# Start-up and first-pair schedule of a hand-synchronised Strassen AdaLN-FFN kernel: buffer for the fourth partial sum, weight-sum splits, first-tile sums and a next-pair load

A Trainium2 kernel in raw Bass, reviewed for correctness before it was run.

## The reference

~~~python
import numpy as np
import jax
import jax.numpy as jnp
def _softmax(x, axis=-1):
    return jax.nn.softmax(x, axis=axis)
def _gelu(x):
    return jax.nn.gelu(x, approximate=True)
def _silu(x):
    return jax.nn.silu(x)
def _sigmoid(x):
    return jax.nn.sigmoid(x)
def _layernorm(x, axis=-1, eps=1e-05):
    m = jnp.mean(x, axis=axis, keepdims=True)
    v = jnp.var(x, axis=axis, keepdims=True)
    return (x - m) / jnp.sqrt(v + eps)
def _scatter_add(tgt, idx, src, axis=0):
    return tgt.at[idx].add(src)
def _segment_sum(src, seg, n):
    return jax.ops.segment_sum(src, seg, n)
kernel_name = 'mk_adaln_ffn_d1_seqx_r2_4e7306'
def setup_inputs(seed: int=0):
    np.random.seed(seed)
    _w = jnp.asarray
    def _rec_inputs():
        import jax
        import jax.numpy as jnp
        _rk = jax.random.key(seed)
        x = -8.015e-05 + 0.9999 * jax.random.normal(jax.random.fold_in(_rk, 1), (16, 512, 1024), jnp.float32)
        _lenS = 512 - jax.random.randint(jax.random.fold_in(_rk, 7), (16,), 0, max(1, 512 // 4) + 1, jnp.int32)
        _lenS2 = 512 - jax.random.randint(jax.random.fold_in(_rk, 8), (16,), 0, max(1, 512 // 4) + 1, jnp.int32)
        cond_1024 = 0.00191187 + 0.999416 * jax.random.normal(jax.random.fold_in(_rk, 11), (16, 512), jnp.float32)
        return (x, cond_1024)
    x, cond_1024 = _rec_inputs()
    def _L0_cond_setup():
        import jax, jax.numpy as jnp
        import numpy as np
        B, N, V_DIM, Q_DIM = (128, 100, 1024, 512)
        key = jax.random.key(seed)
        k1, k2, k3, k4 = jax.random.split(key, 4)
        v = jax.random.normal(k1, (B, N, V_DIM), dtype=jnp.float32)
        q = jax.random.normal(k2, (B, Q_DIM), dtype=jnp.float32)
        W3 = jax.random.normal(k3, (Q_DIM, V_DIM), dtype=jnp.float32) * (1.0 / np.sqrt(Q_DIM))
        b3 = jnp.zeros((V_DIM,), dtype=jnp.float32)
        W2 = jax.random.normal(k4, (V_DIM, V_DIM), dtype=jnp.float32) * (1.0 / np.sqrt(V_DIM))
        b2 = jnp.zeros((V_DIM,), dtype=jnp.float32)
        return {'v': v, 'q': q, 'W3': W3, 'b3': b3, 'W2': W2, 'b2': b2}
    _L0_cond_all = _L0_cond_setup()
    _L0_cond_in = {k: v for k, v in _L0_cond_all.items() if k in ('W3', 'b3', 'W2', 'b2')}
    del _L0_cond_all
    def _L0_ffn_setup():
        import jax, jax.numpy as jnp
        import numpy as np
        B, S, D, E, R, TOP_K = (4, 2048, 1024, 6, 16, 2)
        key = jax.random.key(seed)
        ks = jax.random.split(key, 9)
        scale = 0.02
        return {'x': jax.random.normal(ks[0], (B, S, D), dtype=jnp.float32), 'W_base': jax.random.normal(ks[1], (D, D), dtype=jnp.float32) * scale, 'b_base': jax.random.normal(ks[2], (D,), dtype=jnp.float32) * scale, 'A_s': jax.random.normal(ks[3], (D, R), dtype=jnp.float32) * scale, 'B_s': jax.random.normal(ks[4], (R, D), dtype=jnp.float32) * scale, 'A_r': jax.random.normal(ks[5], (E, D, R), dtype=jnp.float32) * scale, 'B_r': jax.random.normal(ks[6], (E, R, D), dtype=jnp.float32) * scale, 'W_router': jax.random.normal(ks[7], (D, E), dtype=jnp.float32) * scale, 'b_router': jax.random.normal(ks[8], (E,), dtype=jnp.float32) * scale}
    _L0_ffn_all = _L0_ffn_setup()
    _L0_ffn_in = {k: v for k, v in _L0_ffn_all.items() if k in ('W_base', 'b_base', 'A_s', 'B_s', 'A_r', 'B_r', 'W_router', 'b_router')}
    del _L0_ffn_all
    return {'x': x, 'cond_1024': cond_1024, 'L0_cond_W3': _L0_cond_in['W3'], 'L0_cond_b3': _L0_cond_in['b3'], 'L0_cond_W2': _L0_cond_in['W2'], 'L0_cond_b2': _L0_cond_in['b2'], 'L0_ffn_W_base': _L0_ffn_in['W_base'], 'L0_ffn_b_base': _L0_ffn_in['b_base'], 'L0_ffn_A_s': _L0_ffn_in['A_s'], 'L0_ffn_B_s': _L0_ffn_in['B_s'], 'L0_ffn_A_r': _L0_ffn_in['A_r'], 'L0_ffn_B_r': _L0_ffn_in['B_r'], 'L0_ffn_W_router': _L0_ffn_in['W_router'], 'L0_ffn_b_router': _L0_ffn_in['b_router']}
def reference(x, cond_1024, L0_cond_W3, L0_cond_b3, L0_cond_W2, L0_cond_b2, L0_ffn_W_base, L0_ffn_b_base, L0_ffn_A_s, L0_ffn_B_s, L0_ffn_A_r, L0_ffn_B_r, L0_ffn_W_router, L0_ffn_b_router):
    import jax
    import jax.numpy as jnp
    def _L0_cond_ref(v, q, W3, b3, W2, b2):
        import jax, jax.numpy as jnp
        import numpy as np
        B, N, V_DIM, Q_DIM = (128, 100, 1024, 512)
        q_emb = jax.nn.relu(q @ W3 + b3)
        n = v.shape[1]
        v_sum = jnp.sum(v, axis=1, keepdims=True)
        x = (n * v + v_sum) * q_emb[:, None, :]
        return jax.nn.relu(x @ W2 + b2)
    def _L0_ffn_ref(x, W_base, b_base, A_s, B_s, A_r, B_r, W_router, b_router):
        import jax, jax.numpy as jnp
        import numpy as np
        B, S, D, E, R, TOP_K = (4, 2048, 1024, 6, 16, 2)
        base_out = jax.lax.stop_gradient(jnp.einsum('bsd,df->bsf', x, W_base) + b_base)
        shared_out = jnp.einsum('bsr,rf->bsf', jnp.einsum('bsd,dr->bsr', x, A_s), B_s)
        gates = jax.nn.softmax(jnp.einsum('bsd,de->bse', x, W_router) + b_router, axis=-1)
        topk_w, topk_i = jax.lax.top_k(gates, TOP_K)
        w_per_e = jnp.sum(topk_w[..., None] * jax.nn.one_hot(topk_i, E, dtype=x.dtype), axis=2)
        h = jnp.einsum('bsd,edr->bser', x, A_r)
        hw = h * w_per_e[..., None]
        routed_out = jnp.einsum('bser,erf->bsf', hw, B_r)
        return base_out + shared_out + routed_out
    x = x + _L0_ffn_ref(_L0_cond_ref(x, cond_1024, L0_cond_W3, L0_cond_b3, L0_cond_W2, L0_cond_b2), L0_ffn_W_base, L0_ffn_b_base, L0_ffn_A_s, L0_ffn_B_s, L0_ffn_A_r, L0_ffn_B_r, L0_ffn_W_router, L0_ffn_b_router)
    return x
_drawn_inputs = setup_inputs
def setup_inputs(seed=0):
    import zlib
    import numpy as np
    out = dict(_drawn_inputs(seed))
    spreads = {'L0_cond_b3': (0.0, 0.1), 'L0_cond_b2': (0.0, 2.0)}
    factors = {'L0_ffn_b_base': 200.0, 'L0_ffn_b_router': 200.0}
    for name, (base, spread) in spreads.items():
        noise = np.random.default_rng([zlib.crc32(name.encode()), seed]).standard_normal(out[name].shape)
        drawn = base * np.exp(spread * noise) if base else spread * noise
        out[name] = jnp.asarray(drawn.astype(out[name].dtype))
    for name, factor in factors.items():
        out[name] = (out[name] * factor).astype(out[name].dtype)
    return out
~~~

## The kernel before

This version passed the check below.

Parts that the change does not touch are left out, as marked.

~~~python
from contextlib import ExitStack
import concourse.bass as bass
from concourse import mybir
F32 = mybir.dt.float32
F32R = mybir.dt.float32r
ALU = mybir.AluOpType
ACT = mybir.ActivationFunctionType
AX = mybir.AxisListType
P = 128
NPROD = 7
H = 4
G11, G22, G12, G21 = range(4)
ONTO = (2, 3, 4, 6)
BATCH_OF = {G11: 0, G21: 0, G12: 1, G22: 1}
HALF_OF = {G11: 0, G21: 1, G12: 0, G22: 1}
C11, C12, C22, C21 = range(4)
GB, GA = range(2)
Q11, Q12, Q21, Q22 = range(4)
def adaln_ffn(nc, xT, condT, w3, b3, w2, b2, wbase, bbase, acat, bcat, brouter, outT, E, R):
    NB, K, _, T = xT.shape
    NP = NB // 2
    D = K * P
    QK = condT.shape[1]
    AC = P
    assert E + (E + 1) * R <= AC
    TT = T // P
    HALF = K // 2
    OPS = NPROD * H
    LAST = NP - 1
    ALL = 2 * NP
    y_dram = nc.dram_tensor("y_scratch", (NB, K, P, T), F32, kind="Internal").ap()
    hw_dram = nc.dram_tensor("hw_scratch", (NB, AC, T), F32, kind="Internal").ap()
    logits_dram = nc.dram_tensor("logits_scratch", (NB, E, T), F32, kind="Internal").ap()
    gates_dram = nc.dram_tensor("gates_scratch", (NB, E, T), F32, kind="Internal").ap()
    with ExitStack() as ctx:
        def sb(name, shape, dt=F32, stack=ctx):
            return stack.enter_context(nc.sbuf_tensor(name, shape, dt))
        def sem(name):
            return ctx.enter_context(nc.semaphore(name))
# ... lines 40 to 121 left out
        ps = ctx.enter_context(nc.psum_tensor("ps", [P, 8, T], F32))
        Z_BANK = 4
        H_BANK = {GA: 6, GB: 7}
        Q_BANK, QT_BANK, WARM_BANK = 4, 6, 0
# ... lines 126 to 133 left out
        q_turned = sem("q_turned")
        q_biased = sem("q_biased")
        q_ready = sem("q_ready")
        first_hi_done = sem("first_hi_done")
        w2_hi_done = sem("w2_hi_done")
        s4_hi_done = sem("s4_hi_done")
        s3_hi_done = sem("s3_hi_done")
        a22_hi_done = sem("a22_hi_done")
        w2_lo_done = sem("w2_lo_done")
        s_hi_done = sem("s_hi_done")
        s1_made = sem("s1_made")
        s2_made = sem("s2_made")
        s4_made = sem("s4_made")
        s3_made = sem("s3_made")
        const_step = sem("const_step")
        grow_set = sem("grow_set")
        x_loaded = [sem(f"x_loaded{t}") for t in range(4 * H)]
        first_sum = sem("first_sum")
        later_sums = sem("later_sums")
        first_mean = sem("first_mean")
        first_x1 = sem("first_x1")
        x_scaled = {q: sem(f"x_scaled{q}") for q in (G11, G22, G21)}
        shift_made = [sem(f"shift_made{q}") for q in ("a1", "b2", "t1", "a2")]
        shift2_made = sem("shift2_made")
        t1_made = sem("t1_made")
        t2_made = sem("t2_made")
        t3_made = sem("t3_made")
        t4_made = sem("t4_made")
# ... lines 162 to 216 left out
        def slot(g, n, k):
            return H * ((g + n) % 2) + k
        def op_no(g, n, k):
            return OPS * g + H * n + k + 1
        def used_no(g, n, k):
# ... lines 222 to 237 left out
        STEPS = 10
        WB_ORDER = (0, 1, 3, 2, 4, 5, 6)
# ... lines 240 to 242 left out
        def _(sp):
# ... lines 244 to 246 left out
            def load_y(p, q, k):
# ... lines 248 to 255 left out
                sp.dma_start(src[:, tile(q, k), :], y_dram[2 * p + BATCH_OF[q], H * HALF_OF[q] + k]
                             ).then_inc(x_loaded[tile(q, k)], 16)
            def load_next(i, q, k):
                if i < LAST:
                    load_x(i + 1, q, k)
                else:
                    load_y(0, q, k)
            def load_w3(h):
                for k in range(QK):
                    sp.dma_start(w3_raw[:, h, k], w3[h, k]).then_inc(w3_loaded[h * QK + k], 16)
            def load_w2(q, raw, k):
                sp.dma_start(raw[:, k, :], w2[q // 2, H * (q % 2) + k]).then_inc(w2_loaded[H * min(q, Q21) + k], 16)
            def load_quadrant(out, q, done):
                first = K * (q // 2) + H * (q % 2)
# ... lines 270 to 321 left out
            def pair(i):
# ... lines 323 to 331 left out
                    if i > 0:
                        if j == 0:
                            store_logits(i - 1, GA)
                        elif j == 1:
                            load_logits(i - 1, GA)
                        elif j == 2:
                            store_gates(i - 1, GB)
                if last:
                    load_quadrant(wl_raw[:, 1], Q12, wl_loaded[1])
                for k in range(H):
                    sp.wait_ge(lo_done, op_no(i, 3, k))
                    load_next(i, G12, k)
                    if k == 1 and i > 0:
                        load_grow(i - 1, GB)
                if last:
                    sp.wait_ge(bank_done, group_no(i, 2, H - 1))
                    load_quadrant(wl_raw[:, 2], Q21, wl_loaded[2])
                    load_quadrant(wh_raw[:, 2], Q22, wh_loaded[2])
                for k in range(H):
                    sp.wait_ge(lo_done, op_no(i, 4, k))
                    load_next(i, G22, k)
                if i > 0:
# ... lines 354 to 358 left out
                for k in range(H):
                    sp.wait_ge(lo_done, op_no(i, 5, k))
                    load_next(i, G11, k)
                    if k == 0 and i > 0:
# ... lines 363 to 371 left out
                    load_quadrant(wl_raw[:, 4], Q12, wl_loaded[4])
                for k in range(H):
                    sp.wait_ge(lo_done, op_no(i, 6, k))
                    load_next(i, G21, k)
                    if k == 0 and i > 0:
                        store_hw(i - 1, GA)
                    if k > 0:
                        sp.wait_ge(c22_done, four(i, k - 1))
                        sp.dma_start(y_dram[2 * i + 1, H + k - 1], buf3[:, k - 1, :]).then_inc(buf3_stored[k - 1], 16)
                sp.wait_ge(c22_done, four(i, H - 1))
                sp.dma_start(y_dram[2 * i + 1, K - 1], buf3[:, H - 1, :]).then_inc(buf3_stored[H - 1], 16)
                if last:
                    sp.wait_ge(bank_done, group_no(i, 5, H - 1))
                    load_quadrant(wl_raw[:, 5], Q11, wl_loaded[5])
                    load_quadrant(wh_raw[:, 5], Q21, wh_loaded[5])
                for j in range(H):
                    sp.wait_ge(c21_done, four(i, j))
                    sp.dma_start(y_dram[2 * i, H + j], buf2[:, j, :]).then_inc(buf2_stored[j], 16)
            for i in range(NP):
                pair(i)
            def load_ha(p):
# ... lines 393 to 411 left out
            def pair2(p):
# ... lines 413 to 428 left out
                for k in range(H):
                    sp.wait_ge(lo_done, op_no(g, 3, k))
                    sp.dma_start(src[:, tile(G12, k), :], xT[2 * p, k]).then_inc(x_loaded[tile(G12, k)], 16)
                    if k == 1 and p == 0:
                        store_gates(LAST, GB)
# ... lines 434 to 437 left out
                for k in range(H):
                    sp.wait_ge(lo_done, op_no(g, 4, k))
                    sp.dma_start(src[:, tile(G22, k), :], xT[2 * p, H + k]).then_inc(x_loaded[tile(G22, k)], 16)
                for j in range(H):
                    sp.wait_ge(c11_out, four(p, j))
                    sp.dma_start(outT[2 * p, j], buf1[:, j, :]).then_inc(buf1_stored[j], 16)
                    sp.dma_start(src[:, tile(G12, j), :], xT[2 * p + 1, H + j]).then_inc(x_loaded[tile(G12, j)], 16)
                for j in range(H):
                    sp.wait_ge(buf1_stored[j], 16 * (2 * g + 1))
# ... lines 447 to 449 left out
                if more:
                    for k in range(H):
                        sp.wait_ge(lo_done, op_no(g, 5, k))
                        load_y(p + 1, G11, k)
                    if p == 0:
# ... lines 455 to 529 left out
        def _(act):
            def x_scale(i, q, k):
                t = tile(q, k)
                act.wait_ge(x_loaded[t], 16 * (i + 1))
                if i == 0:
                    act.wait_ge(q_ready, 1 + HALF_OF[q])
                nc.scalar.activation(src[:, t, :], src[:, t, :], ACT.Identity,
                                     scale=qn[:, H * HALF_OF[q] + k, 2 * i + BATCH_OF[q]:2 * i + BATCH_OF[q] + 1],
                                     accum_out=vsum[:, t:t + 1]).then_inc(x_scaled[q], 1)
            def free(g, n, k):
                if k < H - 1:
# ... lines 541 to 543 left out
            def high(g, n, k, first=False):
# ... lines 545 to 561 left out
                else:
                    act.wait_ge(x_loaded[t], loads(g, q))
                    func = ACT.Copy if n == 0 else ACT.Relu
                if not first:
                    free(g, n, k)
                if shifted:
                    nc.scalar.activation(act_hi[:, slot(g, n, k), :], source[:, t, :], ACT.Identity,
                                         bias=shift[:, t:t + 1]).then_inc(hi_done, 1)
                else:
                    nc.scalar.activation(act_hi[:, slot(g, n, k), :], source[:, t, :], func).then_inc(hi_done, 1)
            def y_high(i, c, j):
# ... lines 573 to 577 left out
                elif c == C22:
                    act.wait_ge(c22_done, four(i, j))
                    func = ACT.Relu
                else:
# ... lines 582 to 589 left out
            def copy_p0(g, j):
# ... lines 591 to 593 left out
                if 0 < g <= NP:
                    act.wait_ge(y_used, y_no(g - 1, C12, j))
                nc.scalar.activation(buf1[:, j, :], ps[:, j, :], ACT.Copy).then_inc(p0_copied, 1)
            def copy_u2(g, j):
                act.wait_ge(bank_done, group_no(g, 2, j))
                if g > 0:
                    act.wait_ge(buf2_stored[j], 16 * g)
                if 0 < g <= NP:
                    act.wait_ge(y_used, y_no(g - 1, C21, j))
                nc.scalar.activation(buf2[:, j, :], ps[:, j, :], ACT.Copy).then_inc(u2_copied, 1)
            def copy_u4(g, j):
                act.wait_ge(bank_done, group_no(g, 3, j))
                act.wait_ge(t4_made, four(g, j))
                act.wait_ge(t3_made, four(g, j))
                act.wait_ge(lo_done, op_no(g, 2, j))
                nc.scalar.activation(buf3[:, j, :], ps[:, j, :], ACT.Copy).then_inc(u4_copied, 1)
            def relu(i, j):
                act.wait_ge(c11_done, four(i, j))
                nc.scalar.activation(buf1[:, j, :], buf1[:, j, :], ACT.Relu).then_inc(relu_done, 1)
            def c12(i, j):
                act.wait_ge(bank_done, group_no(i, 4, j))
                act.wait_ge(buf1_stored[j], 16 * (2 * i + 1))
                act.wait_ge(y_used, y_no(i, C11, j))
                nc.scalar.activation(buf1[:, j, :], ps[:, j, :], ACT.Relu, bias=b2_sb[:, j:j + 1]
                                     ).then_inc(c12_done, 1)
            def copy_h(i, w):
                act.wait_ge(y_used, y_no(i, C22 if w == GB else C21, H - 1))
                if i > 0:
                    act.wait_ge(hw_stored[w], 16 * i)
                nc.scalar.activation(h_sb[w][:], ps[0:AC, H_BANK[w], :], ACT.Copy).then_inc(h_copied, 1)
            def exponent(i, w):
                act.wait_ge(shift_ready, gate_no(i, w))
                nc.scalar.activation(ex[:], logits[:], ACT.Exp).then_inc(exp_done, 1)
            def first_hi(k):
                act.wait_ge(first_x1, k + 1)
                act.wait_ge(first_mean, k + 1)
                nc.scalar.activation(act_hi[:, slot(0, 0, k), :], src[:, tile(G11, k), :], ACT.Identity,
                                     bias=shift[:, tile(G11, k):tile(G11, k) + 1]).then_inc(hi_done, 1)
            def first_w2(k):
                act.wait_ge(w2_loaded[H * Q11 + k], 16)
                nc.scalar.activation(w_hi[:, 0, k, :], r11[:, k, :], ACT.Copy).then_inc(first_hi_done, 1)
            def first_total(k):
                t = tile(G11, k)
                act.wait_ge(x_loaded[t], 16)
                nc.scalar.activation(src[:, t, :], src[:, t, :], ACT.Copy,
                                     accum_out=vsum[:, t:t + 1]).then_inc(later_sums, 1)
            first_w2(0)
            first_total(1)
            first_hi(0)
            act.wait_ge(q_sum, 2)
            nc.scalar.activation(qrow[:, D // 2:D], ps[0:NB, Q_BANK + 1, :], ACT.Copy).then_inc(q_copied, 1)
            first_w2(1)
            first_total(2)
            first_hi(1)
            first_w2(2)
            first_total(3)
            first_hi(2)
            first_w2(3)
            x_scale(0, G21, 0)
            first_hi(3)
            for k in range(1, H):
                x_scale(0, G21, k)
                high(0, 1, k - 1, True)
            high(0, 1, H - 1, True)
            for k in range(H):
                x_scale(0, G22, k)
            for j in range(H):
                copy_p0(0, j)
            def sum_high(n, raw, k):
                act.wait_ge(s2_made if n == 2 else s1_made, k + 1)
                nc.scalar.activation(w_hi[:, n, k, :], raw[:, k, :], ACT.Copy).then_inc(s_hi_done, 1)
            sum_high(2, s2, 0)
            sum_high(2, s2, 1)
            high(0, 2, 0)
            sum_high(2, s2, 2)
            high(0, 2, 1)
            sum_high(2, s2, 3)
            high(0, 2, 2)
            high(0, 2, 3)
            act.wait_ge(a_loaded, 16)
            nc.scalar.activation(a_hi[:], a_raw[:], ACT.Copy).then_inc(a_hi_made, 1)
            act.wait_ge(bias_loaded, 16 * 4)
            def wb_high(n, k):
                if n == 3:
                    act.wait_ge(bank_done, group_no(LAST, 3, H - 1))
                    act.wait_ge(wb_s1, k + 1)
                elif n == 2:
                    act.wait_ge(wb_s2, k + 1)
                elif n == 4:
# ... lines 683 to 687 left out
                nc.scalar.activation(w_hi[:, n, k, :], wl_raw[:, 2 if n == 3 else n, k, :], ACT.Copy
                                     ).then_inc(wb_hi_done, 1)
            def s3_high(k):
                act.wait_ge(s3_made, k + 1)
                nc.scalar.activation(w_hi[:, 5, k, :], r21[:, k, :], ACT.Copy).then_inc(s3_hi_done, 1)
            def pair(i):
                last = i == LAST
                if i > 0:
                    y_high(i - 1, C21, 0)
                    for j in range(H):
                        high(i, 1, j)
                        if j == 0:
                            copy_h(i - 1, GB)
                        else:
                            y_high(i - 1, C21, j)
                            copy_p0(i, j - 1)
                    copy_p0(i, H - 1)
                if i == 0:
                    relu(0, 0)
                    relu(0, 1)
                    for j in range(H):
                        act.wait_ge(lo_done, op_no(0, 2, H - 1))
                        sum_high(3, s12, j)
                    for j in range(H):
                        high(0, 3, j)
                    for j in range(H):
                        copy_u2(0, j)
                    for k in range(H):
                        act.wait_ge(s4_made, k + 1)
                        act.wait_ge(w2_lo_done, 2 * H + k + 1)
                        nc.scalar.activation(w_hi[:, 4, k, :], r12[:, k, :], ACT.Copy).then_inc(s4_hi_done, 1)
                    for k in range(H):
                        high(0, 4, k)
                    copy_u4(0, 0)
                    copy_u4(0, 1)
                    y_high(0, C11, 0)
                    relu(0, 2)
                    relu(0, 3)
                    copy_u4(0, 2)
                    y_high(0, C11, 1)
                    s3_high(0)
                    s3_high(1)
                    y_high(0, C11, 2)
                    s3_high(2)
                    copy_u4(0, 3)
                    s3_high(3)
                    high(0, 5, 0)
                    high(0, 5, 1)
                    c12(0, 0)
                    high(0, 5, 2)
                    high(0, 5, 3)
                    y_high(0, C11, 3)
                    c12(0, 1)
                    y_high(0, C12, 0)
                    c12(0, 2)
                    y_high(0, C12, 1)
                    c12(0, 3)
                    for k in range(H):
                        act.wait_ge(w2_lo_done, 4 * H + k + 1)
                        nc.scalar.activation(w_hi[:, 6, k, :], r22[:, k, :], ACT.Copy).then_inc(a22_hi_done, 1)
                    for k in range(H):
                        high(0, 6, k)
# ... lines 750 to 835 left out
            def lr_high_d(p):
                act.wait_ge(hd_made, p + 1)
                act.wait_ge(lr_done, four(p, H - 1))
                nc.scalar.activation(ha_hi[:], hd[:], ACT.Copy).then_inc(lr_hi_done, 1)
            def pair2(p):
                g = NP + p
# ... lines 842 to 858 left out
                if p == 0:
                    exponent(LAST, GB)
                    act.wait_ge(low_loaded, 16)
                    nc.scalar.activation(low_hi[:], low_raw[:], ACT.Copy).then_inc(low_hi_done, 1)
                lr_high_a(p)
                for j in range(H):
# ... lines 865 to 895 left out
        def _(dve):
            def condition(h):
# ... lines 898 to 900 left out
                dve.wait_ge(q_turned, h + 1)
                nc.vector.tensor_tensor(part, q_tok[h], bias, ALU.add).then_inc(q_biased, 1)
                dve.wait_ge(q_biased, 2 * h + 1)
                nc.vector.tensor_scalar(scaled, part, 0.0, float(T), ALU.max, ALU.mult).then_inc(q_biased, 1)
                nc.vector.tensor_scalar(part, part, 0.0, None, ALU.max).then_inc(q_ready, 1)
            def first_w2_low(k):
                dve.wait_ge(first_hi_done, k + 1)
                nc.vector.tensor_tensor(w_lo[:, 0, k, :], r11[:, k, :], w_hi[:, 0, k, :].bitcast(F32),
                                        ALU.subtract).then_inc(w2_lo_done, 1)
            def w2_low(n, raw, ks=range(H)):
                for k in ks:
                    if n == 4:
                        dve.wait_ge(s4_hi_done, k + 1)
                    elif n == 5:
                        dve.wait_ge(s3_hi_done, k + 1)
                    elif n == 6:
                        dve.wait_ge(a22_hi_done, k + 1)
                    elif n == 1:
                        dve.wait_ge(w2_hi_done, k + 1)
                    else:
                        dve.wait_ge(s_hi_done, H * (n - 2) + k + 1)
                    nc.vector.tensor_tensor(w_lo[:, n, k, :], raw[:, k, :], w_hi[:, n, k, :].bitcast(F32),
                                            ALU.subtract).then_inc(w2_lo_done, 1)
            def low(g, n, k):
                s = slot(g, n, k)
                if n == 2:
                    source = buf3[:, k, :]
                else:
                    t = tile({0: G11, 1: G21, 3: G12, 4: G22, 5: G11, 6: G21}[n], k)
                    source = src[:, t, :]
                dve.wait_ge(hi_done, op_no(g, n, k))
                if g < NP and n in (0, 1, 3, 4):
                    nc.vector.scalar_tensor_tensor(act_lo[:, s, :], source, shift[:, t:t + 1],
                                                   act_hi[:, s, :].bitcast(F32), ALU.add,
                                                   ALU.subtract).then_inc(lo_done, 1)
                elif g >= NP and n in (1, 4):
                    nc.vector.scalar_tensor_tensor(act_lo[:, s, :], source, 0.0, act_hi[:, s, :].bitcast(F32),
                                                   ALU.max, ALU.subtract).then_inc(lo_done, 1)
                else:
                    nc.vector.tensor_tensor(act_lo[:, s, :], source, act_hi[:, s, :].bitcast(F32),
                                            ALU.subtract).then_inc(lo_done, 1)
            def t1(g, k):
                t, a = tile(G12, k), tile(G11, k)
                if g < NP:
                    dve.wait_ge(x_loaded[t], 16 * (g + 1))
                    if g > 0:
                        dve.wait_ge(x_scaled[G11], scaled_no(g, G11, k))
                    nc.vector.scalar_tensor_tensor(src[:, t, :], src[:, t, :], qn[:, k, 2 * g + 1:2 * g + 2],
                                                   src[:, a, :], ALU.mult, ALU.subtract,
                                                   accum_out=vsum[:, t:t + 1]).then_inc(t1_made, 1)
                else:
                    dve.wait_ge(x_loaded[t], loads(g, G12))
                    dve.wait_ge(x_loaded[a], loads(g, G11))
                    nc.vector.tensor_tensor(src[:, t, :], src[:, t, :], src[:, a, :], ALU.subtract
                                            ).then_inc(t1_made, 1)
            def t2(g, k):
# ... lines 957 to 966 left out
                else:
                    dve.wait_ge(x_loaded[tile(G22, k)], loads(g, G22))
                    nc.vector.scalar_tensor_tensor(buf3[:, k, :], src[:, tile(G22, k), :], 0.0,
                                                   src[:, tile(G12, k), :], ALU.max, ALU.subtract).then_inc(t2_made, 1)
            def t3(g, k):
                t = tile(G11, k)
                dve.wait_ge(t2_made, four(g, k))
                if g < NP:
                    nc.vector.scalar_tensor_tensor(src[:, t, :], buf3[:, k, :], shift[:, t:t + 1], src[:, t, :],
                                                   ALU.subtract, ALU.subtract).then_inc(t3_made, 1)
                else:
                    nc.vector.tensor_tensor(src[:, t, :], buf3[:, k, :], src[:, t, :], ALU.subtract
                                            ).then_inc(t3_made, 1)
            def t4(g, k):
                dve.wait_ge(lo_done, op_no(g, 1, k))
                if g < NP:
                    t = tile(G21, k)
                    nc.vector.scalar_tensor_tensor(src[:, t, :], src[:, t, :], shift[:, t:t + 1], buf3[:, k, :],
                                                   ALU.add, ALU.subtract).then_inc(t4_made, 1)
                else:
                    nc.vector.scalar_tensor_tensor(src[:, tile(G21, k), :], src[:, tile(G21, k), :], 0.0,
                                                   buf3[:, k, :], ALU.max, ALU.subtract).then_inc(t4_made, 1)
            def add_bank(bank, bias, buf, done):
                nc.vector.scalar_tensor_tensor(buf, ps[:, bank, :], bias, buf, ALU.add, ALU.add).then_inc(done, 1)
            def c11(g, j):
                dve.wait_ge(p0_copied, four(g, j))
                dve.wait_ge(bank_done, group_no(g, 1, j))
                bias = b2_sb if g < NP else bb_sb
                add_bank(Z_BANK + (j % 2 if g > 0 else j), bias[:, j:j + 1], buf1[:, j, :], c11_done)
            def c22(g, j):
                dve.wait_ge(u4_copied, four(g, j))
                dve.wait_ge(bank_done, group_no(g, 5, j))
                bias = b2_sb if g < NP else bb_sb
                add_bank(j, bias[:, H + j:H + j + 1], buf3[:, j, :], c22_done)
            def c21(g, j):
                dve.wait_ge(u2_copied, four(g, j))
                dve.wait_ge(bank_done, group_no(g, 6, j))
                bias = b2_sb if g < NP else bb_sb
                add_bank(j, bias[:, H + j:H + j + 1], buf2[:, j, :], c21_done)
            def y_low(i, c, j):
                if c == C11:
                    dve.wait_ge(buf1_stored[j], 16 * (2 * i + 1))
                elif c == C12:
# ... lines 1010 to 1018 left out
                if c in (C11, C12):
                    nc.vector.tensor_tensor(lo, y, hi, ALU.subtract).then_inc(ylo_done, 1)
                else:
                    nc.vector.scalar_tensor_tensor(lo, y, 0.0, hi, ALU.max,
                                                   ALU.subtract).then_inc(ylo_done, 1)
            over_experts = [P, TT, E]
            pairs = [P, TT, E, E]
            by_token = lambda v: v[:].rearrange("p e t -> p t e")
            def gate_logits(i, w):
# ... lines 1028 to 1030 left out
                nc.vector.tensor_tensor(tok, tok, br_sb[:, :].unsqueeze(1).to_broadcast(over_experts),
                                        ALU.add).then_inc(gate_step, 1)
                dve.wait_ge(gate_step, STEPS * (n - 1) + 1)
                nc.vector.reduce_max(lmax[:], tok, axis=AX.X).then_inc(gate_step, 1)
                dve.wait_ge(gate_step, STEPS * (n - 1) + 2)
                nc.vector.tensor_tensor(tok, tok, lmax[:, :].unsqueeze(2).to_broadcast(over_experts),
                                        ALU.subtract).then_inc(shift_ready, 1)
            def gate_weights(i, w):
                n = gate_no(i, w)
# ... lines 1040 to 1062 left out
                assert step[0] == STEPS
            def gate_apply(i, w):
                n = gate_no(i, w)
                h = h_sb[w]
                dve.wait_ge(grow_loaded, 16 * E * n)
                nc.vector.tensor_tensor(h[:], h[:], grow[:], ALU.mult).then_inc(hw_ready, 1)
            nc.vector.memset(zeros[:], 0.0).then_inc(warm_set, 1)
            dve.wait_ge(q_sum, 1)
            nc.vector.tensor_copy(qrow[:, 0:D // 2], ps[0:NB, Q_BANK, :]).then_inc(q_copied, 1)
            dve.wait_ge(x_loaded[tile(G11, 0)], 16)
            nc.vector.reduce_sum(vsum[:, H * G11:H * G11 + 1], src[:, tile(G11, 0), :], axis=AX.X).then_inc(first_sum, 1)
            dve.wait_ge(bias_loaded, 16)
            condition(0)
            for k in range(H):
                t = tile(G11, k)
                if k == 0:
                    dve.wait_ge(first_sum, 1)
                else:
                    dve.wait_ge(later_sums, k)
                dve.wait_ge(q_ready, 1)
                nc.vector.tensor_scalar(src[:, t, :], src[:, t, :], qn[:, k, 0:1], None,
                                        ALU.mult).then_inc(first_x1, 1)
                nc.vector.tensor_tensor(shift[:, t:t + 1], vsum[:, t:t + 1], q1[:, k, 0:1],
                                        ALU.mult).then_inc(first_mean, 1)
                first_w2_low(k)
                low(0, 0, k)
                if k == 2:
                    condition(1)
# ... lines 1091 to 1095 left out
            def sums(k):
                dve.wait_ge(w2_loaded[H * Q21 + k], 32)
                nc.vector.tensor_tensor(s12[:, k, :], r21[:, k, :], r22[:, k, :], ALU.add).then_inc(s1_made, 1)
                dve.wait_ge(s1_made, k + 1)
                nc.vector.tensor_tensor(s2[:, k, :], s12[:, k, :], r11[:, k, :], ALU.subtract).then_inc(s2_made, 1)
            sums(0)
            sums(1)
            for k in range(H):
                t2(0, k)
                w2_low(2, s2, (k,))
                low(0, 2, k)
                if k + 2 < H:
                    sums(k + 2)
            dve.wait_ge(bias_loaded, 16 * 4)
            dve.wait_ge(const_step, 2 + E)
            def first_pair():
                c11(0, 0)
                c11(0, 1)
                w2_low(3, s12)
                for j in range(H):
                    low(0, 3, j)
                for k in range(H):
                    dve.wait_ge(s2_made, k + 1)
                    dve.wait_ge(w2_lo_done, H + k + 1)
                    nc.vector.tensor_tensor(r12[:, k, :], r12[:, k, :], s2[:, k, :], ALU.subtract).then_inc(s4_made, 1)
                t3(0, 0)
                t4(0, 0)
                w2_low(4, r12)
                for j in range(H):
                    low(0, 4, j)
                def s3(k):
                    nc.vector.tensor_tensor(r21[:, k, :], r11[:, k, :], r21[:, k, :], ALU.subtract).then_inc(s3_made, 1)
                t3(0, 1)
                t4(0, 1)
                dve.wait_ge(a_hi_made, 1)
                nc.vector.tensor_tensor(a_lo[:], a_raw[:], a_hi[:].bitcast(F32), ALU.subtract).then_inc(a_made, 1)
                c11(0, 2)
                c11(0, 3)
                y_low(0, C11, 0)
                t3(0, 2)
                t4(0, 2)
                for k in range(H):
                    s3(k)
                y_low(0, C11, 1)
                t3(0, 3)
                t4(0, 3)
                w2_low(5, r21, (0, 1))
                y_low(0, C11, 2)
                w2_low(5, r21, (2, 3))
                for j in range(H):
                    low(0, 5, j)
                y_low(0, C11, 3)
                y_low(0, C12, 0)
                c22(0, 0)
                y_low(0, C12, 1)
                c22(0, 1)
                w2_low(6, r22)
                low(0, 6, 0)
                low(0, 6, 1)
                y_low(0, C12, 2)
                low(0, 6, 2)
                low(0, 6, 3)
# ... lines 1158 to 1160 left out
            def wb_low(n, k):
                dve.wait_ge(wb_hi_done, wb_no(n, k))
                nc.vector.tensor_tensor(w_lo[:, n, k, :], wl_raw[:, 2 if n == 3 else n, k, :],
                                        w_hi[:, n, k, :].bitcast(F32), ALU.subtract).then_inc(wb_lo_done, 1)
            def wb_sum_1(k):
                dve.wait_ge(wl_loaded[2], 16)
                dve.wait_ge(wh_loaded[2], 16)
                nc.vector.tensor_tensor(wl_raw[:, 2, k, :], wl_raw[:, 2, k, :], wh_raw[:, 2, k, :],
                                        ALU.add).then_inc(wb_s1, 1)
            def wb_sum_2(k):
                dve.wait_ge(wb_lo_done, wb_no(3, k))
                dve.wait_ge(wh_loaded[2], 32)
                nc.vector.tensor_tensor(wl_raw[:, 2, k, :], wl_raw[:, 2, k, :], wh_raw[:, 2, k, :],
                                        ALU.subtract).then_inc(wb_s2, 1)
            def wb_sum_4(k):
                dve.wait_ge(wb_s2, k + 1)
                dve.wait_ge(wl_loaded[4], 16)
                nc.vector.tensor_tensor(wl_raw[:, 4, k, :], wl_raw[:, 4, k, :], wl_raw[:, 2, k, :],
                                        ALU.subtract).then_inc(wb_s4, 1)
            def wb_sum_3(k):
                dve.wait_ge(wl_loaded[5], 16)
                dve.wait_ge(wh_loaded[5], 16)
                nc.vector.tensor_tensor(wl_raw[:, 5, k, :], wl_raw[:, 5, k, :], wh_raw[:, 5, k, :],
                                        ALU.subtract).then_inc(wb_s3, 1)
            def pair(i):
                if i == 0:
# ... lines 1187 to 1404 left out
        def _(pe):
# ... lines 1406 to 1416 left out
            def turn(h):
# ... lines 1418 to 1421 left out
                tr.then_inc(q_turned, 1)
            def warm(count):
                for _ in range(count):
                    nc.tensor.matmul(ps[:, WARM_BANK, :], zeros[:, 0:P], zeros[:], start=True, stop=True)
            pe.wait_ge(warm_set, 1)
            warm(8)
            pe.wait_ge(cond_loaded, 16)
            project(0, range(QK))
            project(1, (0, 1))
            pe.wait_ge(const_step, 3)
            turn(0)
            project(1, range(2, QK))
            warm(4)
            def bank_free(g, n, j):
                if n == 0:
                    if g > 0:
                        pe.wait_ge(c21_done, four(g - 1, j))
                elif n == 1:
                    if g == 0:
                        pe.wait_ge(q_ready, 2)
                    elif j >= 2:
                        pe.wait_ge(c11_done, four(g, j - 2))
# ... lines 1444 to 1453 left out
                elif n == 4:
                    pe.wait_ge(u4_copied, four(g, j))
                elif n == 5:
                    pe.wait_ge(c12_done, four(g, j))
                else:
                    pe.wait_ge(c22_done, four(g, j))
            def group(g, n, j, low_rank=None):
                bank_free(g, n, j)
                bank = j if n != 1 else Z_BANK + j % 2
                cols = slice(j * P, (j + 1) * P)
                for k in range(H):
                    if j == 0:
                        pe.wait_ge(lo_done, op_no(g, n, k))
                        if g == 0:
                            pe.wait_ge(w2_lo_done, H * n + k + 1)
# ... lines 1469 to 1483 left out
            def first_groups(n):
                onto = n in ONTO
                for k in range(H):
                    pe.wait_ge(lo_done, op_no(0, n, k))
                    pe.wait_ge(w2_lo_done, H * n + k + 1)
                    for j in range(H):
# ... lines 1490 to 1574 left out
def kernel(x, cond_1024, L0_cond_W3, L0_cond_b3, L0_cond_W2, L0_cond_b2, L0_ffn_W_base, L0_ffn_b_base, L0_ffn_A_s,
# ... lines 1576 to 1608 left out
    args = [nc.dram_tensor(n, a.shape, mb.dt.from_np(a.dtype), kind="ExternalInput").ap() for n, a in arrays.items()]
    out = nc.dram_tensor("outT", (nb, k, P, t), mb.dt.from_np(x.dtype), kind="ExternalOutput").ap()
# ... lines 1611 to 1614 left out
~~~

## The change

The change shortens the critical path of the first pair. The partial sum U4 is parked in the spent `src` tiles of G12 instead of `buf3`, so `copy_u4` no longer waits for `t3` and `t4`, and the next pair's G12 load moves behind `c22`. The high and low splits for products 3 and 4 run earlier, interleaved tile by tile, with separate semaphores for the two weight sums. ScalarE computes all four initial G11 row sums, and two warm-up matmuls are dropped.

~~~diff
--- before.py
+++ after.py
@@ -139,18 +139,18 @@
         s4_hi_done = sem("s4_hi_done")
         s3_hi_done = sem("s3_hi_done")
         a22_hi_done = sem("a22_hi_done")
         w2_lo_done = sem("w2_lo_done")
-        s_hi_done = sem("s_hi_done")
+        s2_hi_done = sem("s2_hi_done")
+        s1_hi_done = sem("s1_hi_done")
         s1_made = sem("s1_made")
         s2_made = sem("s2_made")
         s4_made = sem("s4_made")
         s3_made = sem("s3_made")
         const_step = sem("const_step")
         grow_set = sem("grow_set")
         x_loaded = [sem(f"x_loaded{t}") for t in range(4 * H)]
         first_sum = sem("first_sum")
-        later_sums = sem("later_sums")
         first_mean = sem("first_mean")
         first_x1 = sem("first_x1")
         x_scaled = {q: sem(f"x_scaled{q}") for q in (G11, G22, G21)}
         shift_made = [sem(f"shift_made{q}") for q in ("a1", "b2", "t1", "a2")]
@@ -337,12 +337,12 @@
                         elif j == 2:
                             store_gates(i - 1, GB)
                 if last:
                     load_quadrant(wl_raw[:, 1], Q12, wl_loaded[1])
-                for k in range(H):
+                for k in range(H if i > 0 else 0):
                     sp.wait_ge(lo_done, op_no(i, 3, k))
                     load_next(i, G12, k)
-                    if k == 1 and i > 0:
+                    if k == 1:
                         load_grow(i - 1, GB)
                 if last:
                     sp.wait_ge(bank_done, group_no(i, 2, H - 1))
                     load_quadrant(wl_raw[:, 2], Q21, wl_loaded[2])
@@ -377,10 +377,14 @@
                         store_hw(i - 1, GA)
                     if k > 0:
                         sp.wait_ge(c22_done, four(i, k - 1))
                         sp.dma_start(y_dram[2 * i + 1, H + k - 1], buf3[:, k - 1, :]).then_inc(buf3_stored[k - 1], 16)
+                        if i == 0:
+                            load_next(0, G12, k - 1)
                 sp.wait_ge(c22_done, four(i, H - 1))
                 sp.dma_start(y_dram[2 * i + 1, K - 1], buf3[:, H - 1, :]).then_inc(buf3_stored[H - 1], 16)
+                if i == 0:
+                    load_next(0, G12, H - 1)
                 if last:
                     sp.wait_ge(bank_done, group_no(i, 5, H - 1))
                     load_quadrant(wl_raw[:, 5], Q11, wl_loaded[5])
                     load_quadrant(wh_raw[:, 5], Q21, wh_loaded[5])
@@ -602,8 +606,11 @@
                     act.wait_ge(y_used, y_no(g - 1, C21, j))
                 nc.scalar.activation(buf2[:, j, :], ps[:, j, :], ACT.Copy).then_inc(u2_copied, 1)
             def copy_u4(g, j):
                 act.wait_ge(bank_done, group_no(g, 3, j))
+                if g == 0:
+                    nc.scalar.activation(src[:, tile(G12, j), :], ps[:, j, :], ACT.Copy).then_inc(u4_copied, 1)
+                    return
                 act.wait_ge(t4_made, four(g, j))
                 act.wait_ge(t3_made, four(g, j))
                 act.wait_ge(lo_done, op_no(g, 2, j))
                 nc.scalar.activation(buf3[:, j, :], ps[:, j, :], ACT.Copy).then_inc(u4_copied, 1)
@@ -635,14 +642,15 @@
             def first_total(k):
                 t = tile(G11, k)
                 act.wait_ge(x_loaded[t], 16)
                 nc.scalar.activation(src[:, t, :], src[:, t, :], ACT.Copy,
-                                     accum_out=vsum[:, t:t + 1]).then_inc(later_sums, 1)
+                                     accum_out=vsum[:, t:t + 1]).then_inc(first_sum, 1)
+            first_total(0)
             first_w2(0)
-            first_total(1)
             first_hi(0)
             act.wait_ge(q_sum, 2)
             nc.scalar.activation(qrow[:, D // 2:D], ps[0:NB, Q_BANK + 1, :], ACT.Copy).then_inc(q_copied, 1)
+            first_total(1)
             first_w2(1)
             first_total(2)
             first_hi(1)
             first_w2(2)
@@ -660,17 +668,24 @@
             for j in range(H):
                 copy_p0(0, j)
             def sum_high(n, raw, k):
                 act.wait_ge(s2_made if n == 2 else s1_made, k + 1)
-                nc.scalar.activation(w_hi[:, n, k, :], raw[:, k, :], ACT.Copy).then_inc(s_hi_done, 1)
+                nc.scalar.activation(w_hi[:, n, k, :], raw[:, k, :], ACT.Copy
+                                     ).then_inc(s2_hi_done if n == 2 else s1_hi_done, 1)
             sum_high(2, s2, 0)
             sum_high(2, s2, 1)
             high(0, 2, 0)
+            sum_high(3, s12, 0)
             sum_high(2, s2, 2)
             high(0, 2, 1)
+            sum_high(3, s12, 1)
             sum_high(2, s2, 3)
             high(0, 2, 2)
+            sum_high(3, s12, 2)
+            sum_high(3, s12, 3)
             high(0, 2, 3)
+            for k in range(H):
+                high(0, 3, k)
             act.wait_ge(a_loaded, 16)
             nc.scalar.activation(a_hi[:], a_raw[:], ACT.Copy).then_inc(a_hi_made, 1)
             act.wait_ge(bias_loaded, 16 * 4)
             def wb_high(n, k):
@@ -702,36 +717,26 @@
                             y_high(i - 1, C21, j)
                             copy_p0(i, j - 1)
                     copy_p0(i, H - 1)
                 if i == 0:
+                    for j in range(H):
+                        copy_u2(0, j)
                     relu(0, 0)
                     relu(0, 1)
-                    for j in range(H):
-                        act.wait_ge(lo_done, op_no(0, 2, H - 1))
-                        sum_high(3, s12, j)
-                    for j in range(H):
-                        high(0, 3, j)
-                    for j in range(H):
-                        copy_u2(0, j)
                     for k in range(H):
                         act.wait_ge(s4_made, k + 1)
                         act.wait_ge(w2_lo_done, 2 * H + k + 1)
                         nc.scalar.activation(w_hi[:, 4, k, :], r12[:, k, :], ACT.Copy).then_inc(s4_hi_done, 1)
-                    for k in range(H):
                         high(0, 4, k)
-                    copy_u4(0, 0)
-                    copy_u4(0, 1)
+                    for j in range(H):
+                        copy_u4(0, j)
                     y_high(0, C11, 0)
                     relu(0, 2)
                     relu(0, 3)
-                    copy_u4(0, 2)
                     y_high(0, C11, 1)
-                    s3_high(0)
-                    s3_high(1)
+                    for k in range(H):
+                        s3_high(k)
                     y_high(0, C11, 2)
-                    s3_high(2)
-                    copy_u4(0, 3)
-                    s3_high(3)
                     high(0, 5, 0)
                     high(0, 5, 1)
                     c12(0, 0)
                     high(0, 5, 2)
@@ -917,9 +922,9 @@
                         dve.wait_ge(a22_hi_done, k + 1)
                     elif n == 1:
                         dve.wait_ge(w2_hi_done, k + 1)
                     else:
-                        dve.wait_ge(s_hi_done, H * (n - 2) + k + 1)
+                        dve.wait_ge(s2_hi_done if n == 2 else s1_hi_done, k + 1)
                     nc.vector.tensor_tensor(w_lo[:, n, k, :], raw[:, k, :], w_hi[:, n, k, :].bitcast(F32),
                                             ALU.subtract).then_inc(w2_lo_done, 1)
             def low(g, n, k):
                 s = slot(g, n, k)
@@ -996,9 +1001,13 @@
             def c22(g, j):
                 dve.wait_ge(u4_copied, four(g, j))
                 dve.wait_ge(bank_done, group_no(g, 5, j))
                 bias = b2_sb if g < NP else bb_sb
-                add_bank(j, bias[:, H + j:H + j + 1], buf3[:, j, :], c22_done)
+                if g == 0:
+                    nc.vector.scalar_tensor_tensor(buf3[:, j, :], ps[:, j, :], bias[:, H + j:H + j + 1],
+                                                   src[:, tile(G12, j), :], ALU.add, ALU.add).then_inc(c22_done, 1)
+                else:
+                    add_bank(j, bias[:, H + j:H + j + 1], buf3[:, j, :], c22_done)
             def c21(g, j):
                 dve.wait_ge(u2_copied, four(g, j))
                 dve.wait_ge(bank_done, group_no(g, 6, j))
                 bias = b2_sb if g < NP else bb_sb
@@ -1068,18 +1077,13 @@
                 nc.vector.tensor_tensor(h[:], h[:], grow[:], ALU.mult).then_inc(hw_ready, 1)
             nc.vector.memset(zeros[:], 0.0).then_inc(warm_set, 1)
             dve.wait_ge(q_sum, 1)
             nc.vector.tensor_copy(qrow[:, 0:D // 2], ps[0:NB, Q_BANK, :]).then_inc(q_copied, 1)
-            dve.wait_ge(x_loaded[tile(G11, 0)], 16)
-            nc.vector.reduce_sum(vsum[:, H * G11:H * G11 + 1], src[:, tile(G11, 0), :], axis=AX.X).then_inc(first_sum, 1)
             dve.wait_ge(bias_loaded, 16)
             condition(0)
             for k in range(H):
                 t = tile(G11, k)
-                if k == 0:
-                    dve.wait_ge(first_sum, 1)
-                else:
-                    dve.wait_ge(later_sums, k)
+                dve.wait_ge(first_sum, k + 1)
                 dve.wait_ge(q_ready, 1)
                 nc.vector.tensor_scalar(src[:, t, :], src[:, t, :], qn[:, k, 0:1], None,
                                         ALU.mult).then_inc(first_x1, 1)
                 nc.vector.tensor_tensor(shift[:, t:t + 1], vsum[:, t:t + 1], q1[:, k, 0:1],
@@ -1108,44 +1112,40 @@
                     sums(k + 2)
             dve.wait_ge(bias_loaded, 16 * 4)
             dve.wait_ge(const_step, 2 + E)
             def first_pair():
+                for k in range(H):
+                    w2_low(3, s12, (k,))
+                    low(0, 3, k)
                 c11(0, 0)
                 c11(0, 1)
-                w2_low(3, s12)
-                for j in range(H):
-                    low(0, 3, j)
                 for k in range(H):
                     dve.wait_ge(s2_made, k + 1)
                     dve.wait_ge(w2_lo_done, H + k + 1)
                     nc.vector.tensor_tensor(r12[:, k, :], r12[:, k, :], s2[:, k, :], ALU.subtract).then_inc(s4_made, 1)
-                t3(0, 0)
-                t4(0, 0)
-                w2_low(4, r12)
-                for j in range(H):
-                    low(0, 4, j)
-                def s3(k):
-                    nc.vector.tensor_tensor(r21[:, k, :], r11[:, k, :], r21[:, k, :], ALU.subtract).then_inc(s3_made, 1)
-                t3(0, 1)
-                t4(0, 1)
+                for k in range(H):
+                    w2_low(4, r12, (k,))
+                    low(0, 4, k)
                 dve.wait_ge(a_hi_made, 1)
                 nc.vector.tensor_tensor(a_lo[:], a_raw[:], a_hi[:].bitcast(F32), ALU.subtract).then_inc(a_made, 1)
                 c11(0, 2)
                 c11(0, 3)
+                t3(0, 0)
+                t3(0, 1)
                 y_low(0, C11, 0)
+                for k in range(H):
+                    nc.vector.tensor_tensor(r21[:, k, :], r11[:, k, :], r21[:, k, :], ALU.subtract).then_inc(s3_made, 1)
+                w2_low(5, r21, (0, 1))
+                y_low(0, C11, 1)
                 t3(0, 2)
-                t4(0, 2)
-                for k in range(H):
-                    s3(k)
-                y_low(0, C11, 1)
                 t3(0, 3)
-                t4(0, 3)
-                w2_low(5, r21, (0, 1))
+                w2_low(5, r21, (2, 3))
                 y_low(0, C11, 2)
-                w2_low(5, r21, (2, 3))
                 for j in range(H):
                     low(0, 5, j)
                 y_low(0, C11, 3)
+                for j in range(H):
+                    t4(0, j)
                 y_low(0, C12, 0)
                 c22(0, 0)
                 y_low(0, C12, 1)
                 c22(0, 1)
@@ -1430,9 +1430,9 @@
             project(1, (0, 1))
             pe.wait_ge(const_step, 3)
             turn(0)
             project(1, range(2, QK))
-            warm(4)
+            warm(2)
             def bank_free(g, n, j):
                 if n == 0:
                     if g > 0:
                         pe.wait_ge(c21_done, four(g - 1, j))
~~~

## The check

The check is the build for the chip, then a run in the instruction-level simulator with its race detector on. The run must end, and the outputs must be finite and agree with the reference within bounds. The ways it can end:

A. it passes
B. a data race: two accesses to the same memory (SBUF, PSUM or DRAM) that nothing orders, a PSUM bank conflict among them
C. a semaphore race: a wait that different increments can meet, or an increment or clear that is not ordered with a wait and can change what the wait sees
D. deadlock or hang: instructions wait on each other for ever, whether the build finds the cycle, the simulator stops, or the run times out
E. NaN or inf turns up in an output or on the way
F. wrong values: finite, but they differ from the reference by more than the check allows
G. a read of memory that was never written or still holds another tile's data, or an access out of bounds
H. the build refuses the kernel: no space, an operand or instruction that the hardware rules do not allow, or a check of the builder such as low-precision accumulation
I. the chip stops the program with an error

## The review, before the run

**U4 in `src[G12]`, least trusted.**
- `copy_u4(0, j)` overwrites the tile after only `bank_done` of group (0,3,j).
- The older readers are `t2(0,j)`, `high(0,3,j)` and `low(0,3,j)`.
- Product 3 cannot finish a bank on PE until `pe.wait_ge(lo_done, op_no(g, n, k))` has passed for all four k. DVE issues `t2` before `low(0,2)` and `low(0,3)`. All readers are therefore finished.
- `c22(0,j)` reads the tile after `dve.wait_ge(u4_copied, four(g, j))`.
- The refill `load_next(0, G12, k - 1)` follows `sp.wait_ge(c22_done, four(i, k - 1))`, and tile 3 follows the fourth count.
- There is still one G12 load per tile per pair, so `x_loaded` reaches 32 for `t1(1,k)` as before.
- The refill needs only `low(0,6,*)` and `c22(0,*)`. A cycle would need `t1(1,k)` issued on DVE ahead of one of these. The three omitted lines at the end of `first_pair` fit the two missing `c22` calls.

**`buf3`.** ScalarE no longer writes it in pair 0. `c22(0,j)` writes it after `t3` and `t4` have read it on the same in-order engine. `condition` already has this pattern with no wait: `scaled` is computed from `part`, then `part` is overwritten. `t3` waits on `t2_made` and all four precede `t4`, so `t4`'s read is ordered.

**Split semaphores.** ScalarE now issues the n=2 and n=3 sums interleaved, so one counter waited at `H * (n - 2) + k + 1` would no longer have matched the tiles. `s2_hi_done` and `s1_hi_done` each count 1 to 4 and are waited at `k + 1`.

**Dropped wait before `sum_high(3)`.** It writes `w_hi[:, 3]` earlier. The instructions that lost their order before it include `sums`, `t2`, `w2_low(2)`, `low(0,2)` and `c11`. Every raw weight or sum they read is needed after the old write too, so none can share that storage.

**Trace of ScalarE against DVE.**
- `high(0,2,1)` sits behind `s2_made` 3, which `sums(2)` gives after `low(0,2,0)`. `high(0,2,2)` sits behind `s2_made` 4, after `low(0,2,1)`. No cycle.
- `high(0,3,k)` needs product 1's slots. Product 1 needs `q_ready` 2, not `c11`.
- `copy_u2` needs product 2. `relu(0,0)` needs `c11(0,0)`, which DVE reaches after `low(0,3,3)`.
- `w_hi[:, 4, k]` keeps both of its waits. `low(0,4,k)` and `w2_low(4)` alternate in the same order on both engines.
- `s3_high` follows `y_high(0, C11, 1)`. DVE makes all s3 sums after `y_low(0, C11, 0)`, which needs only the first relu, its store and its high part.
- `high(0,6,k)` gets `t4_made` before `y_low(0, C12, 0)`.

**Counters.** `hi_done`, `lo_done` and `w2_lo_done` still rise in product order 0 to 6. `t3_made`, `t4_made` and `u4_copied` rise in tile order.

**Start-up.** `first_sum` counts 1 to 4, all from ScalarE, and each `first_total(k)` waits on its load. `first_total(1)` now follows `q_sum` 2. PE reaches that without DVE's second trip. ScalarE's `qrow` copy still follows `first_hi(0)`, so it cannot stand in for DVE's `q_copied`.

**PSUM.** `c11(0,2)` and `c11(0,3)` still drain banks 6 and 7 before `y_low(0, C11, 0)` releases the low-rank product there. Product 4 waits on `u4_copied` before it touches bank j. `c22` has one PSUM tensor input.

**Reused shifts.** `t4` reads `shift[G21]` later. The next pair's G21 load follows `low(0,6,k)`, which follows `t4`.

**Numerics.** These are the same sums in fp32. Only the reduction engine for one tile changes.

The remaining doubt is in code not shown: aliases, and any other user of the removed semaphores.

A 86%, B 5%, C 2%, D 4%, E 0.5%, F 1%, G 0.5%, H 1%, I 0%.

Forecast: A

## The result

The version failed with a data race.

~~~text
RaceCondition: Single-core race (core 0)
WRITE(buf3) without proper synchronization with prior op READ(buf3) which is DVE instruction #102, but this WRITE is only synchronized with DVE instructions through #100.
Prior Instruction I-5371 : DVE TensorScalarPtr wait:S[lo_done]>=5 out=[dt.float32@src_set+6144:[[8192, 128], [1, 512]]] in=[dt.float32@src_set+6144:[[8192, 128], [1, 512]], dt.float32@shift_set+12:[[16, 128], [1, 1]], dt.float32@buf3_set:[[2048, 128], [1, 512]]] op0=AluOpType.add reverse0=False op1=AluOpType.subtract reverse1=False apply_transpose=False is_tensor_scalar_addr=False is_scalar_tensor_tensor=True is_tensor_tensor_scan=False negate_second_output=False  update:S[t4_made]++1
Current Instruction I-5383 : DVE TensorScalarPtr wait:S[bank_done]>=21 out=[dt.float32@buf3_set:[[2048, 128], [1, 512]]] in=[dt.float32@ps_set:[[4096, 128], [1, 512]], dt.float32@b2_sb_set+4:[[8, 128], [1, 1]], dt.float32@src_set+4096:[[8192, 128], [1, 512]]] op0=AluOpType.add reverse0=False op1=AluOpType.add reverse1=False apply_transpose=False is_tensor_scalar_addr=False is_scalar_tensor_tensor=True is_tensor_tensor_scan=False negate_second_output=False  update:S[c22_done]++1
Prior Instruction Traceback:
  File
~~~

## The repair

A later version passed the same check. Against the failing version:

~~~diff
--- before.py
+++ after.py
@@ -997,18 +997,19 @@
                 dve.wait_ge(p0_copied, four(g, j))
                 dve.wait_ge(bank_done, group_no(g, 1, j))
                 bias = b2_sb if g < NP else bb_sb
                 add_bank(Z_BANK + (j % 2 if g > 0 else j), bias[:, j:j + 1], buf1[:, j, :], c11_done)
             def c22(g, j):
                 dve.wait_ge(u4_copied, four(g, j))
                 dve.wait_ge(bank_done, group_no(g, 5, j))
                 bias = b2_sb if g < NP else bb_sb
                 if g == 0:
+                    dve.wait_ge(t4_made, j + 1)
                     nc.vector.scalar_tensor_tensor(buf3[:, j, :], ps[:, j, :], bias[:, H + j:H + j + 1],
                                                    src[:, tile(G12, j), :], ALU.add, ALU.add).then_inc(c22_done, 1)
                 else:
                     add_bank(j, bias[:, H + j:H + j + 1], buf3[:, j, :], c22_done)
             def c21(g, j):
                 dve.wait_ge(u2_copied, four(g, j))
                 dve.wait_ge(bank_done, group_no(g, 6, j))
                 bias = b2_sb if g < NP else bb_sb
                 add_bank(j, bias[:, H + j:H + j + 1], buf2[:, j, :], c21_done)
~~~

## Why

The fault is that `c22(0,0)` overwrites `buf3[:, 0, :]` and no semaphore orders that write after the read by `t4(0,0)`.

The operands in the message identify both instructions.
- The prior one uses `src_set+6144`. 6144 / 512 is tile 12, which is `tile(G21, 0)` with H = 4. It waits for `lo_done` 5, which is `op_no(0, 1, 0)` = 4 + 1, and it updates `t4_made`. It is `t4(0,0)`, reading `buf3` at offset 0.
- The current one reads `src_set+4096`, tile 8 = `tile(G12, 0)`, and `b2_sb_set+4`, column H + 0. It writes `buf3` at offset 0 and updates `c22_done`. It is `c22(0,0)`.

Before the change the order ran through ScalarE. `copy_u4` was the instruction that overwrote `buf3`, and it first met `act.wait_ge(t4_made, four(g, j))`. `c22` then waited for `u4_copied`, so it inherited that order.

The change gave `copy_u4` an early return for `g == 0`, ahead of that wait. The first overwrite of `buf3` after `t4` thus moved to the new out-of-place instruction in `c22`. `u4_copied` 1 now says that product 3's first bank was copied, and nothing about `t4`.

The other wait of `c22` does not help. `bank_done` 21 fits group (0, 5, 0), 4 * 5 + 1. PE waits for `lo_done` of product 5 tile by tile inside that group, so the group ends after all four k. The change also moved the `t4` loop behind the `low(0, 5, j)` loop and `y_low(0, C11, 3)`.

With one number per computing instruction, `t4(0,0)` at #102 puts `y_low(0, C11, 3)` at #101 and `low(0,5,3)` at #100. That is exactly the message's "through #100". This numbering is inferred, but it agrees with the waits. The reads of `buf3` by `t3` come earlier in the code and so fall inside the covered range.

The repair adds `dve.wait_ge(t4_made, j + 1)` before the write for `g == 0`. `t4` ends in `.then_inc(t4_made, 1)` and runs in tile order, so count j + 1 means that `t4(0,j)` has finished reading. The wait cannot block for ever, because `t4(0, j)` precedes `c22(0, j)` on DVE.

This is a true order on the reader's completion, so it cures the race and does not merely hide it. The wait is the only line of the repair. Everything else in the change (U4 in `src[G12]`, the later G12 load, the split semaphores, the start-up sums, the shorter warm-up) stayed and passed.

Three things are not settled.
- The tool reports one pair, so whether `c22(0,1)` to `c22(0,3)` were also unordered is not shown. The repair covers all four.
- The waits in the lines left out of `y_low` are not shown. The message shows only that they did not reach #102.
- `condition` reads `part` into `scaled` and then overwrites `part` with no wait, and it passed. There the writer also reads `part` in place, while `c22` for `g == 0` does not read `buf3`. Whether the checker turns on that difference is not shown.

## On a chip

No harm is shown. The Trainium skill page "VectorE: DVE Perf Modes" measures stale data for a same-engine read-after-write between consecutive instructions and says that one intervening DVE op removes it. Here it is a write after a read with four DVE instructions between (three `t4` and one `y_low`, by code order), a case that page does not measure, so whether only the checker objects is not settled.

## The review in hindsight

The review reached the right buffer and dismissed it: "`c22(0,j)` writes it after `t3` and `t4` have read it on the same in-order engine. `condition` already has this pattern with no wait". It assumed that DVE program order counts as order for the race detector, and it took one passing case as proof. The cases differ in the printed code: `condition` overwrites `part` in place, while the new `c22` writes `buf3` without reading it.

The change itself showed the gap. The early return in `copy_u4` skips `act.wait_ge(t4_made, four(g, j))`, the link that `u4_copied` used to carry to `c22`. The `t4` loop now stands after `low(0, 5, j)`, the last DVE work that `bank_done` of group (0, 5, 0) depends on. Asking which wait of `c22(0,0)` implies `t4_made` would have found none.

The place marked "least trusted", U4 in `src[G12]`, was sound: the repaired version keeps it and passes. The checks of the split semaphores and counters also held. B received 5%.

## What to carry to other kernels

When a change drops a wait because its instruction no longer touches a buffer, find the next writer of that buffer and name the wait that now orders it after every earlier reader. Look also for waits further on that were inheriting their order through the dropped one. Off TensorE, program order on one engine is not an order to rely on under the race detector, and one accepted same-engine overwrite does not show that another will be accepted.
